# A change to a kernel

A Trainium2 kernel in raw Bass. Each change is traced through the code before it is run; then its result is given, and at the end why.

## The inputs

From the reference program:

~~~python
kernel_name = 'mk_macaron_d1_jaxref_r4_137a34'
_drawn_inputs = setup_inputs
def setup_inputs(seed: int=0):
    np.random.seed(seed)
    _w = jnp.asarray
    def _L0_attn_setup():
        import jax, jax.numpy as jnp
        import numpy as np
        B, N, C = (4, 1370, 256)
        H, DH = (16, C // 16)
        N_ROPE = 1369
        def _rotate_half(x):
            x1, x2 = jnp.split(x, 2, axis=-1)
            return jnp.concatenate([-x2, x1], axis=-1)
        def _rope_apply(x, sin, cos):
            return x * cos + _rotate_half(x) * sin
        key = jax.random.key(seed)
        ks = jax.random.split(key, 7)
        return {'x': jax.random.normal(ks[0], (B, N, C), dtype=jnp.float32), 'sin': jax.random.normal(ks[1], (N_ROPE, DH), dtype=jnp.float32), 'cos': jax.random.normal(ks[2], (N_ROPE, DH), dtype=jnp.float32), 'w_qkv': jax.random.normal(ks[3], (C, 3 * C), dtype=jnp.float32) * C ** (-0.5), 'b_qkv': jax.random.normal(ks[4], (3 * C,), dtype=jnp.float32) * 0.02, 'w_proj': jax.random.normal(ks[5], (C, C), dtype=jnp.float32) * C ** (-0.5), 'b_proj': jax.random.normal(ks[6], (C,), dtype=jnp.float32) * 0.02}
    _L0_attn_in = _L0_attn_setup()
    def _L0_ffn_setup():
        import jax, jax.numpy as jnp
        import numpy as np
        B, T, D, F_FF, E, TOP_K = (8, 512, 256, 1024, 8, 2)
        CAP_FACTOR = 1.25
        key = jax.random.key(seed)
        ks = jax.random.split(key, 7)
        s = 0.02
        return {'x': jax.random.normal(ks[0], (B, T, D), dtype=jnp.float32), 'w_router': jax.random.normal(ks[1], (D, E), dtype=jnp.float32) * s, 'b_router': jnp.zeros((E,), dtype=jnp.float32), 'w1': jax.random.normal(ks[2], (E, D, F_FF), dtype=jnp.float32) * s, 'b1': jnp.zeros((E, F_FF), dtype=jnp.float32), 'w2': jax.random.normal(ks[3], (E, F_FF, D), dtype=jnp.float32) * s, 'b2': jnp.zeros((E, D), dtype=jnp.float32)}
    _L0_ffn_in = _L0_ffn_setup()
    _d = {'L0_attn_x': _L0_attn_in['x'], 'L0_attn_sin': _L0_attn_in['sin'], 'L0_attn_cos': _L0_attn_in['cos'], 'L0_attn_w_qkv': _L0_attn_in['w_qkv'], 'L0_attn_b_qkv': _L0_attn_in['b_qkv'], 'L0_attn_w_proj': _L0_attn_in['w_proj'], 'L0_attn_b_proj': _L0_attn_in['b_proj'], 'L0_ffn_w_router': _L0_ffn_in['w_router'], 'L0_ffn_b_router': _L0_ffn_in['b_router'], 'L0_ffn_w1': _L0_ffn_in['w1'], 'L0_ffn_b1': _L0_ffn_in['b1'], 'L0_ffn_w2': _L0_ffn_in['w2'], 'L0_ffn_b2': _L0_ffn_in['b2']}
    _x0 = _d['L0_attn_x']
    _d['L0_attn_x'] = jax.random.normal(jax.random.fold_in(jax.random.key(seed), 1), (2, 2048, 256), dtype=_x0.dtype)
    del _x0
    return _d
def setup_inputs(seed=0):
    import zlib
    import numpy as np
    out = dict(_drawn_inputs(seed))
    spreads = {'L0_ffn_b_router': (0.0, 0.1), 'L0_ffn_b1': (0.0, 0.318), 'L0_ffn_b2': (0.0, 0.1)}
    factors = {}
    for name, (base, spread) in spreads.items():
        noise = np.random.default_rng([zlib.crc32(name.encode()), seed]).standard_normal(out[name].shape)
        drawn = base * np.exp(spread * noise) if base else spread * noise
        out[name] = jnp.asarray(drawn.astype(out[name].dtype))
    for name, factor in factors.items():
        out[name] = (out[name] * factor).astype(out[name].dtype)
    return out
~~~

## The kernel

This version passes the check below. Parts that the changes do not touch are left out, as marked.

~~~python
from contextlib import ExitStack
import concourse.bass as bass
from concourse import mybir
F32, F32R, BF16, I32 = mybir.dt.float32, mybir.dt.float32r, mybir.dt.bfloat16, mybir.dt.int32
ALU = mybir.AluOpType
ACT = mybir.ActivationFunctionType
AX = mybir.AxisListType
P = 128
B, T, D = 2, 2048, 256
N = B * T
KD = D // P
H, DH = 16, 16
HALF = DH // 2
N_ROPE = 1369
PREFIX = T - N_ROPE
# ... lines 16 to 18 left out
SLOT_TILES = CAP // P
TILES = N // P
CHUNK = 512
CT = CHUNK // P
NCH = N // CHUNK
BCH = T // CHUNK
# ... lines 25 to 27 left out
NH = B * H
KT = T // P
PARTS = 3
# ... lines 31 to 34 left out
FT = 4
HT = P // DH
HH = CAP // 2
def wait(eng, sem, value):
    if not isinstance(value, int) or value > 0:
        eng.wait_ge(sem, value)
def hold(eng, sem, value, passed):
    if not isinstance(value, int) or value > 0:
        eng.wait_ge(sem, value)
        eng.sem_inc(passed, 1)
# ... lines 45 to 48 left out
        self.eng, self.sem, self.base, self.n = eng, sem, 0, 0
    def add(self, ins):
        ins.then_inc(self.sem, 1)
        self.n += 1
# ... lines 53 to 58 left out
def pair_loop(eng, steps, head, body, pairs):
    head()
    at = steps.n if steps else 0
    body(0, False)
    per = steps.n - at if steps else 0
    with eng.Fori(1, pairs - 1) as i:
        if steps:
            steps.restart(i * per + at)
        body(i, False)
    if steps:
        steps.restart((pairs - 1) * per + at)
    body(pairs - 1, True)
def build(nc, x, sin, cos, w_qkv, b_qkv, w_proj, b_proj, w_router, b_router, w1, b1, w2, b2, out):
    ctx = ExitStack()
    def sem(name):
        return ctx.enter_context(nc.semaphore(name))
    def pair(name):
        return [sem(f"{name}{q}") for q in range(2)]
    def sb(scope, name, shape, dt=F32):
        return scope.enter_context(nc.sbuf_tensor(name, shape, dt))
    def ps(scope, name, shape, dt=F32):
        return scope.enter_context(nc.psum_tensor(name, shape, dt))
# ... lines 81 to 83 left out
    max_rows = nc.dram_tensor("max_rows", [2, P, PARTS * 32], BF16).ap()
    attn = nc.dram_tensor("attn", [NH * 32, T], F32).ap()
    rden = nc.dram_tensor("rden", [NH, T], F32).ap()
    with ctx:
# ... lines 88 to 93 left out
        before = sb(ctx, "before", [P, P], BF16)
# ... lines 95 to 100 left out
        wqk = sb(ctx, "wqk", [P, KD, FT * P])
        wv = sb(ctx, "wv", [P, KD, D])
        wp = sb(ctx, "wp", [P, KD, D])
        bqk = sb(ctx, "bqk", [P, FT])
# ... lines 105 to 107 left out
        cosT = sb(ctx, "cosT", [P, T])
        sinT = sb(ctx, "sinT", [P, T])
# ... lines 110 to 112 left out
        passed = [sem(f"passed_{e}") for e in ("dve", "pool", "sp")]
# ... lines 114 to 176 left out
        def prepare(scope):
            wq_nat = sb(scope, "wq_nat", [P, KD, 3 * D])
            tab = sb(scope, "tab", [P, 2, KT, DH])
# ... lines 180 to 185 left out
            def sync(sp):
                sp.dma_start(wq_nat[:], w_qkv.rearrange("(k p) f -> p k f", p=P)).then_inc(small_loaded, 16)
                sp.dma_start(wp[:], w_proj.rearrange("(k p) f -> p k f", p=P)).then_inc(small_loaded, 16)
                sp.dma_start(bv[:], b_qkv[:, 2 * D:3 * D].to_broadcast([P, D])).then_inc(small_loaded, 16)
                sp.dma_start(bp[:], b_proj.to_broadcast([P, D])).then_inc(small_loaded, 16)
                for f in range(FT):
                    for s in range(2):
                        src = b_qkv[0, f * P:(f + 1) * P].rearrange("(h s d) -> s h d", h=HT, s=2)[s]
                        sp.dma_start(bqk[s * 64:(s + 1) * 64, f:f + 1], src).then_inc(small_loaded, 16)
                sp.wait_ge(tab_set, 1)
                t0, p0 = PREFIX // P, PREFIX % P
                for n, src in enumerate((cos, sin)):
                    sp.dma_start(tab[p0:P, n, t0, :], src[0:P - p0, :]).then_inc(tab_loaded, 16)
                    sp.dma_start(tab[:, n, t0 + 1:KT, :],
                                 src[P - p0:N_ROPE, :].rearrange("(t p) d -> p t d", p=P)).then_inc(tab_loaded, 16)
            def gpsimd(pool):
                nc.gpsimd.memset(tab[:, 0], 1.0)
                nc.gpsimd.memset(tab[:, 1], 0.0).then_inc(tab_set, 1)
                pool.wait_ge(small_loaded, 16 * SMALL)
                for k in range(KD):
                    for f in range(FT):
                        dst = wqk[:, k, f * P:(f + 1) * P].rearrange("p (s h d) -> p s h d", s=2, h=HT)
                        src = wq_nat[:, k, f * P:(f + 1) * P].rearrange("p (h s d) -> p s h d", h=HT, s=2)
                        nc.gpsimd.tensor_copy(dst, src)
                nc.gpsimd.tensor_copy(wv[:], wq_nat[:, :, 2 * D:3 * D]).then_inc(weights_made, 1)
                pool.wait_ge(weights_made, 1)
            def vector(dve):
                dve.wait_ge(tab_loaded, 64)
                for g in range(8):
                    n, t0 = g // 4, 4 * (g % 4)
# ... lines 216 to 225 stand in the diff
                    pe.wait_ge(wide_made, g + 1)
                    if g >= 2:
                        pe.wait_ge(tab_written, g - 1)
                    for j in range(4):
                        last = nc.tensor.transpose(prep.banks[g % 2][:, j * P:(j + 1) * P], wide[:, g % 2, j, :], ident[:])
                    last.then_inc(wide_turned, 1)
            def scalar(act):
                for g in range(8):
                    act.wait_ge(wide_turned, g + 1)
                    dst = (cosT, sinT)[g // 4][:, (g % 4) * CHUNK:(g % 4 + 1) * CHUNK]
                    nc.scalar.activation(dst, prep.banks[g % 2], ACT.Copy).then_inc(tab_written, 1)
# ... lines 237 to 257 left out
        def norm_stats(nb, steps, c, q):
            for j in range(CT):
                ins = nc.vector.bn_stats(nb.st[q][:, j, :], nb.x[:, bass.ds(c * CT + j, 1), :].rearrange("p a d -> p (a d)"))
            steps.add(ins)
            steps.settle_alone(passed[0])
            for j in range(CT):
                ins = nc.vector.bn_aggr(nb.mv[q][:, j, :], nb.st[q][:, j, :])
            ins.then_inc(nb.stats, 1)
        def norm_rstd(pool, nb, c, q):
            hold(pool, nb.stats, c + 1, passed[1])
            nc.gpsimd.tensor_scalar(nb.ve[q][:], nb.mv[q][:, :, 1], EPS, None, ALU.add).then_inc(nb.ve_made, 1)
            pool.wait_ge(nb.ve_made, c + 1)
            nc.gpsimd.tensor_tensor(out=nb.rs[q][:], in0=nb.ve[q][:], in1=mhalf[:], op=ALU.pow).then_inc(nb.rstd, 1)
        def norm_apply(dve, nb, c, q):
            wait(dve, nb.turned, c - 1)
            dve.wait_ge(nb.stats, c + 1)
            dve.wait_ge(nb.rstd, c + 1)
            for j in range(CT):
                ins = nc.vector.tensor_scalar(nb.xn[q][:, j, :], nb.x[:, bass.ds(c * CT + j, 1), :].rearrange("p a d -> p (a d)"),
                                              nb.mv[q][:, j, 0:1], nb.rs[q][:, j:j + 1], ALU.subtract, ALU.mult)
            ins.then_inc(nb.normed, 1)
        def norm_turn(pe, nb, c, q):
            pe.wait_ge(nb.normed, c + 1)
            wait(pe, nb.xT_ready, c)
            for k in range(KD):
                for j in range(CT):
                    ins = nc.tensor.transpose(nb.pT[:, k, j * P:(j + 1) * P], nb.xn[q][:, j, k * P:(k + 1) * P], ident[:])
            ins.then_inc(nb.turned, 1)
# ... lines 286 to 295 stand in the diff
                rows = [sb(scope, f"rows{tag}{q}", [P, 2, CT, ROW]) for q in range(2)]
                lg = [sb(scope, f"lg{tag}{q}", [P, CT, NE]) for q in range(2)]
                l2 = [sb(scope, f"l2{tag}{q}", [P, CT, NE]) for q in range(2)]
# ... lines 299 to 313 left out
                gate = sb(scope, f"gate{tag}", [P, 2, CT])
                gsum = sb(scope, f"gsum{tag}", [P, 2, CT])
                dest = [sb(scope, f"dest{tag}{q}", [P, 2, CT], I32) for q in range(2)]
# ... lines 317 to 337 stand in the diff
                def _(sp):
                    if not project:
                        def load(c, q, n):
                            wait(sp, x_loaded[q], 16 * n)
                            sp.dma_start(XR[:, bass.ds(c * CT, CT), :],
                                         x[bass.ds(c * CHUNK, CHUNK), :].rearrange("(t p) d -> p t d", p=P)).then_inc(x_loaded[q], 16)
                        load(0, 0, 0)
                        load(1, 1, 0)
                        start.sync(sp)
                        with sp.Fori(1, NCH // 2) as i:
                            for q in range(2):
                                load(2 * i + q, q, i)
                        quarter = N // 4
                        for g in range(4):
                            sp.wait_ge(routed, 3 + g)
                            if g % 2 == 0:
                                load_weights(sp, g // 2, g // 2)
                            sp.dma_start(resid[m][g * quarter:(g + 1) * quarter, :],
# ... lines 356 to 377 stand in the diff
                        store(q)
                    sp.wait_ge(den_inv, 1)
                    sp.dma_start(reciprocals(1), den[:]).then_inc(rden_stored, 16)
                    sp.wait_ge(rden_stored, 16)
                    with sp.Fori(2, NCH // 2) as i:
                        for q in range(2):
                            load(i, q)
                            store(2 * i + q - 2)
                    for c in (NCH - 2, NCH - 1):
                        store(c)
                @block.tensor
                def _(pe):
                    def attend(c, q):
                        pe.wait_ge(o_made, c + 1)
                        wait(pe, x_ready, c)
                        for j in range(CT):
# ... lines 394 to 400 stand in the diff
                        for j in range(CT):
                            for k in range(KD):
                                ins = nc.tensor.matmul(pL[q][:, j, :], nb.xT[q][:, k, j * P:(j + 1) * P], wr[:, k, :],
                                                       start=(k == 0), stop=(k == KD - 1))
                        ins.then_inc(logits, 1)
# ... lines 406 to 413 left out
                    def head():
                        if project:
                            attend(0, 0)
                            attend(1, 1)
                        else:
                            start.tensor(pe)
                        norm_turn(pe, nb, 0, 0)
                        score(0, 0)
# ... lines 422 to 433 left out
                def _(act):
                    def evacuate(c, q):
                        wait(act, logits, c - 1)
                        norm_evacuate(act, nb, c, q)
                    def body(i, last):
                        for q in range(2):
# ... lines 440 to 446 left out
                            nc.scalar.activation(rows[q][:, :, :, 0:D], nb.xn[q][:].unsqueeze(1).to_broadcast([P, 2, CT, D]),
                                                 ACT.Copy).then_inc(row_copied, 1)
                    def head():
                        if not project:
                            start.scalar(act)
                        evacuate(0, 0)
                    pair_loop(act, None, head, body, NCH // 2)
                @block.gpsimd
                def _(pool):
# ... lines 456 to 468 left out
                    def head():
                        if not project:
                            start.gpsimd(pool)
                        norm_rstd(pool, nb, 0, 0)
                        norm_rstd(pool, nb, 1, 1)
                        pool.wait_ge(slots_ready, 16 * NE * (m + 1))
                    pair_loop(pool, None, head, body, NCH // 2)
                    for q in range(2):
                        pool.wait_ge(scattered[q], 128 * (NCH // 2))
                    pool.wait_ge(spare_ready, 32)
                @block.vector
                def _(dve):
# ... lines 481 to 494 stand in the diff
                        hold(dve, x_ready, c + 1, passed[0])
                    def bc(ap):
                        return ap.unsqueeze(2).to_broadcast([P, CT, NE])
                    def choose(c, q):
                        dve.wait_ge(logits, c + 1)
                        steps.add(nc.vector.tensor_tensor(out=lg[q][:], in0=pL[q],
                                                          in1=br[:].unsqueeze(1).to_broadcast([P, CT, NE]), op=ALU.add))
# ... lines 502 to 519 left out
                        nc.vector.tensor_tensor(out=less[q][:, :, NE], in0=top[q][:, 1, :], in1=top[q][:, 0, :],
                                                op=ALU.subtract).then_inc(less_made, 1)
                    def place(c, q, n):
# ... lines 523 to 545 left out
                        wait(dve, scattered[q], 128 * n)
# ... lines 547 to 555 left out
                        nc.vector.tensor_tensor(out=rows[q][:, :, :, D], in0=gate[:],
                                                in1=gsum[:, 1, :].unsqueeze(1).to_broadcast([P, 2, CT]),
                                                op=ALU.mult).then_inc(routed, 1)
                    def normalise(c, q):
                        wait(dve, row_copied, c - 1)
                        norm_apply(dve, nb, c, q)
                    def head():
                        steps.add(nc.vector.memset(seen[0][:], 0.0))
                        steps.add(nc.vector.memset(seen_b[0][:], 0.0))
# ... lines 565 to 574 stand in the diff
                    def body(i, last):
                        for q in range(2):
                            c = 2 * i + q
                            if project and not last:
                                divide(c + 2, q, i + 1)
                            if not (last and q):
# ... lines 581 to 590 left out
        def experts(m):
            tag = f"e{m}"
            with ExitStack() as scope:
                prep = prepare(scope) if m == 0 else None
                XE = [sb(scope, f"XE{tag}{q}", [P, SLOT_TILES, ROW]) for q in range(2)]
                XT = [sb(scope, f"XT{tag}{p}", [P, KD, CAP], F32R) for p in ("hi", "lo")]
                W1s = [sb(scope, f"W1s{tag}{p}", [P, KD, FF], F32R) for p in ("hi", "lo")]
                W2s = [sb(scope, f"W2s{tag}{p}", [P, KF, D], F32R) for p in ("hi", "lo")]
                hid = [sb(scope, f"hid{tag}{p}", [P, KF, CAP], F32R) for p in ("hi", "lo")]
# ... lines 600 to 610 left out
                o_made, o_out, y_made = sem(f"o_made{tag}"), sem(f"o_out{tag}"), sem(f"y_made{tag}")
# ... lines 612 to 618 left out
                NG = len(GROUPS)
# ... lines 620 to 641 left out
                def _(pe):
                    def turn(e, q, n, g0, g1):
                        pe.wait_ge(x_in[q], 16 * (n + 1))
                        for g in range(g0, g1):
                            a, b = GROUPS[g]
                            wait(pe, x_out, NG * e + g - 1)
                            for j in range(a, b):
                                for k in range(KD):
                                    ins = nc.tensor.transpose(pX[:, (NG * q + g) % 2, k, (j - a) * P:(j - a + 1) * P],
# ... lines 651 to 714 left out
                def _(dve):
                    def evacuate(e, q):
                        for g, (a, b) in enumerate(GROUPS):
                            dve.wait_ge(x_turned, NG * e + g + 1)
                            wait(dve, h_made, KF * e)
                            src = pX[:, (NG * q + g) % 2, :, 0:(b - a) * P]
                            high = XT[0][:, :, a * P:b * P]
                            nc.vector.tensor_copy(high, src).then_inc(xt_hi, 1)
                            dve.wait_ge(xt_hi, NG * e + g + 1)
                            nc.vector.tensor_tensor(out=XT[1][:, :, a * P:b * P], in0=src, in1=high, op=ALU.subtract).then_inc(x_out, 1)
# ... lines 725 to 742 left out
                    def head():
                        low1(0, 0)
                        evacuate(0, 0)
# ... lines 746 to 761 left out
                def _(pool):
# ... lines 763 to 765 left out
                    def low2(e, q):
                        pool.wait_ge(w2_hi, e + 1)
                        nc.gpsimd.tensor_tensor(out=W2s[1][:], in0=W2[q][:], in1=W2s[0][:], op=ALU.subtract).then_inc(w2_lo, 1)
                    def body(i, last):
                        for q in range(2):
                            e = 2 * i + q
                            low2(e, q)
                            wait(pool, added, 16 * SLOT_TILES * e)
# ... lines 774 to 780 left out
        def load_parts(sp, n, dq, dk, sm):
            for s in range(2):
                at = 0
                for part, copies in ((0, 3), (1, 2), (2, 1)):
# ... lines 785 to 789 left out
                    sp.dma_start(dq[rows, :], qs.unsqueeze(0).to_broadcast([copies, HALF, T])).then_inc(sm, 16)
                    sp.dma_start(dk[rows, :], ks[0]).then_inc(sm, 16)
                    at += copies
        def qkv(VA, XR, mq0, mk0, m_loaded):
            with ExitStack() as scope:
                nb = norm_buffers(scope, "q", XR)
                RING = 4
                LAG = 2
                ta = [sb(scope, f"ta{r}", [P, CHUNK]) for r in range(2)]
# ... lines 799 to 815 stand in the diff
                        wait(sp, x_loaded[q], 16 * n)
                        sp.dma_start(XR[:, bass.ds(c * CT, CT), :],
                                     resid[0][bass.ds(c * CHUNK, CHUNK), :].rearrange("(t p) d -> p t d", p=P)).then_inc(x_loaded[q], 16)
                    for q in range(2):
                        load(q, q, 0)
                    with sp.Fori(1, NCH // 2) as i:
                        for q in range(2):
                            load(2 * i + q, q, i)
                    def store(i, k0, k1):
                        for k in range(k0, k1):
                            q, f = divmod(k, FT)
                            sp.wait_ge(low, ITEMS * i + k + 1)
                            sp.wait_ge(mid, ITEMS * i + k + 1)
# ... lines 829 to 843 stand in the diff
                        norm_turn(pe, nb, c, q)
                    def body(i, last):
                        for q in range(2):
                            c = 2 * i + q
                            pe.wait_ge(nb.xT_ready, c + 1)
# ... lines 849 to 857 stand in the diff
                                    continue
                                g = f - 1
                                wait(pe, v_out, 2 * c + g - 1)
                                for j in range(2):
                                    for k in range(KD):
                                        t = 2 * g + j
                                        ins = nc.tensor.matmul(pV[:, g, j, :], nb.xT[q][:, k, t * P:(t + 1) * P], wv[:, k, :],
                                                               start=(k == 0), stop=(k == KD - 1))
                                ins.then_inc(v_made, 1)
                    pair_loop(pe, None, lambda: turn(0, 0), body, NCH // 2)
                @block.scalar
                def _(act):
# ... lines 870 to 915 stand in the diff
                def _(dve):
                    steps = Steps(dve, steps_sem)
# ... lines 918 to 944 stand in the diff
                            q, f = divmod(k, FT)
                            c = 2 * i + q
# ... lines 947 to 968 stand in the diff
                eq = [sb(scope, f"eq{q}", [MROWS, T], BF16) for q in range(2)]
                ek = [sb(scope, f"ek{q}", [MROWS, T], BF16) for q in range(2)]
                RING = 4
                pt = [sb(scope, f"pt{r}", [P, T]) for r in range(RING)]
# ... lines 973 to 989 left out
                scored, exped, summed, o_out = sem("scored"), sem("expeda"), sem("summeda"), sem("o_outa")
                v_ready, bias_added = sem("v_ready"), sem("bias_added")
                den_loaded, den_inv, den_stored = sem("den_loaded0"), sem("den_inv0"), sem("den_stored0")
# ... lines 993 to 1018 left out
                def _(sp):
                    def max_to_rows(h, q):
# ... lines 1021 to 1023 left out
                        src = max_rows[q].rearrange("(b j) (a i) -> a j b i", b=4, a=PARTS)[:, 0:KT]
                        for a in range(PARTS):
                            sp.dma_start(eq[q][QROWS + a:QROWS + a + 1, :].rearrange("o (j b i) -> o j b i", j=KT, b=4),
                                         src[a:a + 1]).then_inc(m_rows[q], 16)
                    def body(n, q):
# ... lines 1029 to 1035 left out
                        else:
                            if exists(n + 1):
                                wait(sp, scored, HALFS * n)
# ... lines 1039 to 1041 left out
                        if isinstance(n, int) and n == NH - 4:
                            for r in range(2):
                                sp.wait_ge(o_stored[r], 16 * H // 2)
                            sp.dma_start(den[:], denominators(0)).then_inc(den_loaded, 16)
                        if isinstance(n, int) and n == NH - 2:
                            sp.wait_ge(den_inv, 1)
                            sp.dma_start(reciprocals(0), den[:]).then_inc(den_stored, 16)
                        if exists(n + 1):
                            max_to_rows(n + 1, 1 - q)
                            if exists(n + 3):
                                sp.wait_ge(m_reduced, MS * (n + 2))
                                load_parts(sp, n + 3, mq[1 - q], mk[1 - q], m_loaded[1 - q])
                    def store(h, q):
# ... lines 1055 to 1064 stand in the diff
                        if t == 0 and j0 == 0:
                            pe.wait_ge(m_loaded[q], 192 * ((h - q) // 2 + 1 if isinstance(h, int) else h // 2 + 1))
                        for j in range(j0, j1):
                            s = 4 * t + j
                            wait(pe, m_reduced, MS * h + (s - MB + 1 if s else 0))
                            nc.tensor.matmul(pM[:, s % MB, :], mq[q][:, t * P:(t + 1) * P], mk[q][:, j * CHUNK:(j + 1) * CHUNK],
                                             start=True, stop=True).then_inc(m_scored, 1)
                    def scores(n, u, g, q):
                        wait(pe, exped, HALFS * n + 2 * u + g - 1)
                        for j in range(2):
                            ins = nc.tensor.matmul(pS[:, g, j, :], ek[q][:, u * P:(u + 1) * P],
                                                   eq[q][:, (2 * g + j) * CHUNK:(2 * g + j + 1) * CHUNK], start=True, stop=True)
                        ins.then_inc(scored, 1)
                    def values(n, u, q):
                        pe.wait_ge(exped, HALFS * n + 2 * u + 2)
                        if u == 0:
                            pe.wait_ge(v_ready, n + 1)
                            wait(pe, o_out, n)
                        for j in range(4):
                            ins = nc.tensor.matmul(pO[32 * j:32 * (j + 1), :], vh[q][:, u, :], pt[u % RING][:, j * CHUNK:(j + 1) * CHUNK],
                                                   start=(u == 0), stop=(u == KT - 1))
                        ins.then_inc(summed, 1)
# ... lines 1087 to 1116 left out
                def _(act):
                    def evacuate(h, q, uses):
                        act.wait_ge(summed, KT * (h + 1))
                        wait(act, o_stored[q], 16 * uses)
                        nc.scalar.activation(oe[q][:], pO[:], ACT.Copy).then_inc(o_out, 1)
# ... lines 1122 to 1162 left out
                def _(pool):
# ... lines 1164 to 1182 left out
                    def body(n, q):
                        if exists(n + 1):
                            hold(pool, summed, KT * n, passed[1])
                            b = (n + 1) // H
                            h0 = ((n + 1) % H) * DH
                            src = VA[:, bass.ds(b * KT, KT), bass.ds(h0, DH)]
                            nc.gpsimd.tensor_copy(vh[1 - q][:, :, 0:DH], src).then_inc(v_ready, 1)
                            split_maxima(n + 1)
                        if not (isinstance(n, int) and n < 0):
                            xs = XR[:, bass.ds(n, 1), :].rearrange("p a d -> p (a d)")
# ... lines 1193 to 1195 left out
        with ExitStack() as scope:
            XR = sb(scope, "XR0", [P, TILES, D])
            route(0, False, XR, setup(scope))
# ... lines 1199 to 1212 stand in the diff
def kernel(**inputs):
    import numpy as np
    import concourse.bacc as bacc
# ... lines 1216 to 1229 left out
~~~

## The check

Each version is built for the chip and then run in the instruction-level simulator with its race detector on. The run must end, and the outputs must be finite and agree with the reference within bounds. A version can fail by a data race, a semaphore race, a deadlock, NaN or inf, wrong values, a read of memory that it has not written, or a refusal by the build. The simulator fills memory that was never written with NaN and refuses most reads of bytes that still belong to an earlier tile.

## Change 1, to the kernel above

~~~diff
--- before.py
+++ after.py
@@ -216,10 +216,9 @@
                     if g >= 2:
                         dve.wait_ge(wide_turned, g - 1)
                     for s in range(2):
-                        src = s if n == 0 else 1 - s
-                        src = tab[:, n, t0:t0 + 4, src * HALF:(src + 1) * HALF].unsqueeze(2).to_broadcast([P, 4, HT, HALF])
+                        src = tab[:, n, t0:t0 + 4, s * HALF:(s + 1) * HALF].unsqueeze(2).to_broadcast([P, 4, HT, HALF])
                         dst = wide[:, g % 2, :, s * 64:(s + 1) * 64].rearrange("p t (h d) -> p t h d", h=HT)
-                        last = nc.vector.tensor_scalar(dst, src, -1.0 if n == 1 and s == 1 else 1.0, None, ALU.mult)
+                        last = nc.vector.tensor_scalar(dst, src, -1.0 if n == 1 and s == 0 else 1.0, None, ALU.mult)
                     last.then_inc(wide_made, 1)
             def tensor(pe):
                 for g in range(8):
@@ -286,10 +285,18 @@
         def norm_evacuate(act, nb, c, q):
             act.wait_ge(nb.turned, c + 1)
             nc.scalar.activation(nb.xT[q][:], nb.pT[:], ACT.Copy).then_inc(nb.xT_ready, 1)
+        def load_sums(sp, i, q, num, rcp, o_loaded):
+            b, qc = i // 2, 2 * (i % 2) + q
+            for k in range(KD):
+                h0 = b * H + k * HT
+                src = attn[bass.ds(h0 * 32, HT * 32), bass.ds(qc * CHUNK, CHUNK)]
+                sp.dma_start(num[q][:, k], src.rearrange("(h r) t -> h r t", r=32)[:, 0:DH, :]).then_inc(o_loaded[q], 16)
+                src = rden[bass.ds(h0, HT), bass.ds(qc * CHUNK, CHUNK)]
+                sp.dma_start(rcp[q][:, k], src.unsqueeze(1).to_broadcast([HT, DH, CHUNK])).then_inc(o_loaded[q], 16)
         def bank_pair(scope, name):
             banks = ps(scope, name, [P, 2, CHUNK])
             return [banks[:, q, 0:CT * NE].rearrange("p (j e) -> p j e", j=CT) for q in range(2)]
-        def route(m, project, XR, start=None):
+        def route(m, project, XR, start=None, num=None, rcp=None, o_loaded=None):
             tag = f"r{m}"
             with ExitStack() as scope:
                 nb = norm_buffers(scope, tag, XR)
@@ -317,21 +324,19 @@
                 pL = bank_pair(scope, f"pL{tag}")
                 pP = bank_pair(scope, f"pP{tag}")
                 steps_sem = sem(f"dve_steps{tag}")
-                x_loaded = pair(f"x_loaded{tag}")
                 row_copied, logits = sem(f"row_copied{tag}"), sem(f"logits{tag}")
                 masked, prefixed = sem(f"masked{tag}"), sem(f"prefixed{tag}")
                 less_made, exped = sem(f"less_made{tag}"), sem(f"exped{tag}")
                 routed, scattered = sem(f"routed{tag}"), pair(f"scattered{tag}")
-                x_ready, x_stored = sem(f"x_ready{tag}"), sem(f"x_stored{tag}")
                 if project:
-                    num = [sb(scope, f"num{q}", [P, KD, CHUNK]) for q in range(2)]
-                    rcp = [sb(scope, f"rcp{q}", [P, KD, CHUNK]) for q in range(2)]
+                    x_ready, x_stored = sem("x_ready"), sem("x_stored")
                     onT = [sb(scope, f"onT{q}", [P, KD, CHUNK]) for q in range(2)]
                     den = sb(scope, "den1", [P, H * T // P])
                     pY = ps(scope, "pY", [P, 2, 2, D])
                     den_loaded, den_inv, rden_stored = sem("den_loaded"), sem("den_inv"), sem("rden_stored")
-                    o_loaded, o_made, projected = pair("o_loaded"), sem("o_made"), sem("projected")
+                    o_made, projected = sem("o_made"), sem("projected")
                 if not project:
+                    x_loaded = pair("x_loaded")
                     start.bank = nb.pT[:, 0, 0:NE * KF]
                 block = scope.enter_context(nc.Block())
                 @block.sync
@@ -356,22 +361,13 @@
                                          x[g * quarter:(g + 1) * quarter, :]).then_inc(resid_ready[m], 16)
                         return
                     def load(i, q):
-                        if not isinstance(i, int) or i > 0:
-                            hold(sp, o_made, 2 * i + q - 1, passed[2])
-                        b, qc = i // 2, 2 * (i % 2) + q
-                        for k in range(KD):
-                            h0 = b * H + k * HT
-                            src = attn[bass.ds(h0 * 32, HT * 32), bass.ds(qc * CHUNK, CHUNK)]
-                            sp.dma_start(num[q][:, k, :], src.rearrange("(h r) t -> h r t", r=32)[:, 0:DH, :]).then_inc(o_loaded[q], 16)
-                            src = rden[bass.ds(h0, HT), bass.ds(qc * CHUNK, CHUNK)]
-                            sp.dma_start(rcp[q][:, k, :], src.unsqueeze(1).to_broadcast([HT, DH, CHUNK])).then_inc(o_loaded[q], 16)
+                        hold(sp, o_made, 2 * i + q - 1, passed[2])
+                        load_sums(sp, i, q, num, rcp, o_loaded)
                     def store(c):
                         sp.wait_ge(x_ready, c + 1)
                         sp.dma_start(resid[m][bass.ds(c * CHUNK, CHUNK), :].rearrange("(t p) d -> p t d", p=P),
                                      XR[:, bass.ds(c * CT, CT), :]).then_inc(x_stored, 16)
                         hold(sp, x_stored, 16 * (c + 1), passed[2])
-                    load(0, 0)
-                    load(0, 1)
                     sp.dma_start(den[:], denominators(1)).then_inc(den_loaded, 16)
                     for q in range(2):
                         load(1, q)
@@ -394,7 +390,8 @@
                             for k in range(KD):
                                 ins = nc.tensor.matmul(pY[:, j // 2, j % 2, :], onT[q][:, k, j * P:(j + 1) * P], wp[:, k, :],
                                                        start=(k == 0), stop=(k == KD - 1))
-                        ins.then_inc(projected, 1)
+                            if j % 2:
+                                ins.then_inc(projected, 1)
                     def score(c, q):
                         pe.wait_ge(nb.xT_ready, c + 1)
                         wait(pe, masked, c - 1)
@@ -481,14 +478,14 @@
                     steps = Steps(dve, steps_sem)
                     def divide(c, q, n):
                         dve.wait_ge(o_loaded[q], 64 * (n + 1))
-                        wait(dve, projected, c - 1)
-                        nc.vector.tensor_tensor(out=onT[q][:], in0=num[q][:], in1=rcp[q][:], op=ALU.mult).then_inc(o_made, 1)
+                        wait(dve, projected, 2 * (c - 1))
+                        nc.vector.tensor_tensor(out=onT[q][:], in0=num[q], in1=rcp[q], op=ALU.mult).then_inc(o_made, 1)
                     def residual(c, q, n):
                         if not project:
                             hold(dve, x_loaded[q], 16 * (n + 1), passed[0])
                             return
-                        dve.wait_ge(projected, c + 1)
                         for g in range(2):
+                            dve.wait_ge(projected, 2 * c + g + 1)
                             xs = XR[:, bass.ds(c * CT + 2 * g, 2), :]
                             ins = nc.vector.tensor_tensor(out=xs, in0=pY[:, g], in1=xs, op=ALU.add)
                         ins.then_inc(x_ready, 1)
@@ -565,10 +562,11 @@
                         if project:
                             divide(0, 0, 0)
                             divide(1, 1, 0)
-                        for c in range(2):
-                            residual(c, c, 0)
-                            norm_stats(nb, steps, c, c)
+                        residual(0, 0, 0)
+                        norm_stats(nb, steps, 0, 0)
+                        residual(1, 1, 0)
                         normalise(0, 0)
+                        norm_stats(nb, steps, 1, 1)
                         if not project:
                             dve.wait_ge(consts, CONSTS)
                             dve.wait_ge(start.first_loaded, 48)
@@ -799,17 +797,20 @@
                 tb = [sb(scope, f"tb{r}", [P, CHUNK]) for r in range(2)]
                 tr = [sb(scope, f"tr{r}", [P, CHUNK]) for r in range(RING)]
                 rem = [sb(scope, f"rem{r}", [P, CHUNK]) for r in range(RING)]
-                spl = [sb(scope, f"spl{r}", [P, PARTS, CHUNK], BF16) for r in range(RING)]
-                pQ = ps(scope, "pQ", [P, 2, CHUNK])
+                rot = [sb(scope, f"rot{r}", [P, CHUNK]) for r in range(2)]
+                ITEMS = 2 * FT
+                spl = [sb(scope, f"spl{k}", [P, PARTS, CHUNK], BF16) for k in range(ITEMS)]
+                QB = FT
+                pQ = ps(scope, "pQ", [P, QB, CHUNK])
                 pV = ps(scope, "pV", [P, 2, 2, D])
                 steps_sem = sem("dve_stepsq")
                 x_loaded = pair("x_loadedq")
                 q_made, q_read, summed = sem("q_made"), sem("q_read"), sem("summed")
                 hi, rem_made, mid, low = sem("hi"), sem("rem_made"), sem("mid"), sem("low")
                 v_made, v_out = sem("v_made"), sem("v_out")
-                stored = [sem(f"parts_stored{r}") for r in range(RING)]
+                rotated, tb_made = sem("rotated"), sem("tb_made")
+                stored = [sem(f"parts_stored{k}") for k in range(ITEMS)]
                 block = scope.enter_context(nc.Block())
-                ITEMS = 2 * FT
                 @block.sync
                 def _(sp):
                     def load(c, q, n):
@@ -829,15 +830,15 @@
                             b, qc = i // 2, 2 * (i % 2) + q
                             base = (b * FT + f) * PARTS * P
                             dst = qk_parts[bass.ds(base, PARTS * P), bass.ds(qc * CHUNK, CHUNK)].rearrange("(a p) t -> p a t", a=PARTS)
-                            sp.dma_start(dst, spl[k % RING][:]).then_inc(stored[k % RING], 16)
+                            sp.dma_start(dst, spl[k][:]).then_inc(stored[k], 16)
                     with sp.Fori(0, NCH // 2 - 1) as i:
                         store(i, 0, ITEMS)
-                    for r in range(RING):
-                        sp.wait_ge(stored[r], 16 * (ITEMS // RING) * (NCH // 2 - 1))
+                    for k in range(ITEMS):
+                        sp.wait_ge(stored[k], 16 * (NCH // 2 - 1))
                     load_parts(sp, 0, mq0, mk0, m_loaded[0])
                     store(NCH // 2 - 1, 0, ITEMS)
-                    for r in range(RING):
-                        sp.wait_ge(stored[r], 16 * (ITEMS // RING) * (NCH // 2))
+                    for k in range(ITEMS):
+                        sp.wait_ge(stored[k], 16 * (NCH // 2))
                 @block.tensor
                 def _(pe):
                     def turn(c, q):
@@ -849,9 +850,9 @@
                             for f in range(FT):
                                 if f == 3 and not (last and q):
                                     turn(c + 1, 1 - q)
-                                wait(pe, q_read, FT * c + f - 1)
+                                wait(pe, q_read, FT * c + f - QB + 1)
                                 for k in range(KD):
-                                    ins = nc.tensor.matmul(pQ[:, f % 2, :], wqk[:, k, f * P:(f + 1) * P], nb.xT[q][:, k, :],
+                                    ins = nc.tensor.matmul(pQ[:, f, :], wqk[:, k, f * P:(f + 1) * P], nb.xT[q][:, k, :],
                                                            start=(k == 0), stop=(k == KD - 1))
                                 ins.then_inc(q_made, 1)
                                 if f not in (1, 2):
@@ -870,46 +871,66 @@
                     def evacuate(c, q):
                         wait(act, q_made, FT * (c - 1))
                         norm_evacuate(act, nb, c, q)
-                    def high(n, r, uses):
+                    def rotate(n, k):
+                        f = k % FT
+                        act.wait_ge(q_made, n + 1)
+                        wait(act, tb_made, n - 1)
+                        for a, b in ((0, 64), (64, 0)):
+                            ins = nc.scalar.activation(rot[k % 2][a:a + 64, :], pQ[b:b + 64, f, :], ACT.Identity,
+                                                       bias=bqk[b:b + 64, f:f + 1])
+                        ins.then_inc(rotated, 1)
+                    def high(n, k, i):
                         act.wait_ge(summed, n + 1)
-                        wait(act, stored[r], 16 * uses)
-                        nc.scalar.activation(spl[r][:, 0, :], tr[r][:], ACT.Copy).then_inc(hi, 1)
-                    def middle(n, r):
+                        wait(act, stored[k], 16 * i)
+                        nc.scalar.activation(spl[k][:, 0, :], tr[k % RING][:], ACT.Copy).then_inc(hi, 1)
+                    def middle(n, k):
                         act.wait_ge(rem_made, n + 1)
-                        nc.scalar.activation(spl[r][:, 1, :], rem[r][:], ACT.Copy).then_inc(mid, 1)
+                        nc.scalar.activation(spl[k][:, 1, :], rem[k % RING][:], ACT.Copy).then_inc(mid, 1)
                     def body(i, last):
                         for k in range(ITEMS):
                             n = ITEMS * i + k
                             if k % FT == 3 and not (last and k >= FT):
                                 evacuate(2 * i + k // FT + 1, 1 - k // FT)
-                            high(n, k % RING, 2 * i + k // RING)
+                            if not (last and k == ITEMS - 1):
+                                rotate(n + 1, k + 1)
+                            high(n, k, i)
                             if not (isinstance(i, int) and i == 0 and k < LAG):
-                                middle(n - LAG, (k - LAG) % RING)
-                    pair_loop(act, None, lambda: evacuate(0, 0), body, NCH // 2)
+                                middle(n - LAG, (k - LAG) % ITEMS)
+                    def head():
+                        evacuate(0, 0)
+                        rotate(0, 0)
+                    pair_loop(act, None, head, body, NCH // 2)
                     total = ITEMS * (NCH // 2)
                     for n in range(total - LAG, total):
-                        middle(n, n % RING)
+                        middle(n, n % ITEMS)
                 @block.gpsimd
                 def _(pool):
-                    def add(n, k):
-                        pool.wait_ge(q_read, n + 1)
-                        wait(pool, rem_made, n - RING + 1)
-                        nc.gpsimd.tensor_tensor(out=tr[k % RING][:], in0=ta[k % 2][:], in1=tb[k % 2][:], op=ALU.add).then_inc(summed, 1)
-                    def lowest(n, r):
+                    def times_sin(n, k, qc):
+                        hold(pool, rotated, n + 1, passed[1])
+                        hold(pool, summed, n - 1, passed[1])
+                        nc.gpsimd.tensor_tensor(out=tb[k % 2][:], in0=rot[k % 2][:], in1=sinT[:, bass.ds(qc * CHUNK, CHUNK)],
+                                                op=ALU.mult).then_inc(tb_made, 1)
+                    def lowest(n, k):
                         pool.wait_ge(mid, n + 1)
-                        nc.gpsimd.tensor_tensor(out=spl[r][:, 2, :], in0=rem[r][:], in1=spl[r][:, 1, :], op=ALU.subtract).then_inc(low, 1)
+                        nc.gpsimd.tensor_tensor(out=spl[k][:, 2, :], in0=rem[k % RING][:], in1=spl[k][:, 1, :],
+                                                op=ALU.subtract).then_inc(low, 1)
                     def body(i, last):
                         for k in range(ITEMS):
                             n = ITEMS * i + k
                             if k % FT == 0 and not (last and k >= FT):
                                 norm_rstd(pool, nb, 2 * i + k // FT + 1, 1 - k // FT)
-                            add(n, k)
+                            if not (last and k == ITEMS - 1):
+                                c = 2 * i + (k + 1) // FT
+                                times_sin(n + 1, k + 1, c % BCH)
                             if not (isinstance(i, int) and i == 0 and k < LAG + 1):
-                                lowest(n - LAG - 1, (k - LAG - 1) % RING)
-                    pair_loop(pool, None, lambda: norm_rstd(pool, nb, 0, 0), body, NCH // 2)
+                                lowest(n - LAG - 1, (k - LAG - 1) % ITEMS)
+                    def head():
+                        norm_rstd(pool, nb, 0, 0)
+                        times_sin(0, 0, 0)
+                    pair_loop(pool, None, head, body, NCH // 2)
                     total = ITEMS * (NCH // 2)
                     for n in range(total - LAG - 1, total):
-                        lowest(n, n % RING)
+                        lowest(n, n % ITEMS)
                     pool.wait_ge(nb.normed, NCH)
                     pool.wait_ge(low, total)
                 @block.vector
@@ -918,27 +939,27 @@
                     def stats(c, q, n):
                         hold(dve, x_loaded[q], 16 * (n + 1), passed[0])
                         norm_stats(nb, steps, c, q)
-                    def rope(n, k, qc):
+                    def times_cos(n, k, qc):
                         f = k % FT
-                        dve.wait_ge(q_made, n + 1)
+                        dve.wait_ge(rotated, n + 1)
                         wait(dve, summed, n - 1)
-                        cs = cosT[:, bass.ds(qc * CHUNK, CHUNK)]
-                        sn = sinT[:, bass.ds(qc * CHUNK, CHUNK)]
-                        nc.vector.scalar_tensor_tensor(out=ta[k % 2][:], in0=pQ[:, f % 2, :], scalar=bqk[:, f:f + 1], in1=cs,
-                                                       op0=ALU.add, op1=ALU.mult)
-                        for a, b in ((0, 64), (64, 0)):
-                            ins = nc.vector.scalar_tensor_tensor(out=tb[k % 2][a:a + 64, :], in0=pQ[b:b + 64, f % 2, :],
-                                                                 scalar=bqk[b:b + 64, f:f + 1], in1=sn[b:b + 64, :],
-                                                                 op0=ALU.add, op1=ALU.mult)
-                        ins.then_inc(q_read, 1)
+                        nc.vector.scalar_tensor_tensor(out=ta[k % 2][:], in0=pQ[:, f, :], scalar=bqk[:, f:f + 1],
+                                                       in1=cosT[:, bass.ds(qc * CHUNK, CHUNK)], op0=ALU.add, op1=ALU.mult).then_inc(q_read, 1)
+                    def add(n, r):
+                        dve.wait_ge(tb_made, n + 1)
+                        dve.wait_ge(q_read, n + 1)
+                        wait(dve, rem_made, n - RING + 1)
+                        nc.vector.tensor_tensor(out=tr[r][:], in0=ta[r % 2][:], in1=tb[r % 2][:], op=ALU.add).then_inc(summed, 1)
                     def remainder(n, r):
                         dve.wait_ge(hi, n + 1)
                         wait(dve, low, n - RING + 1)
-                        nc.vector.tensor_tensor(out=rem[r][:], in0=tr[r][:], in1=spl[r][:, 0, :], op=ALU.subtract).then_inc(rem_made, 1)
+                        nc.vector.tensor_tensor(out=rem[r % RING][:], in0=tr[r % RING][:], in1=spl[r][:, 0, :],
+                                                op=ALU.subtract).then_inc(rem_made, 1)
                     def head():
                         stats(0, 0, 0)
                         stats(1, 1, 0)
                         norm_apply(dve, nb, 0, 0)
+                        times_cos(0, 0, 0)
                     def body(i, last):
                         for k in range(ITEMS):
                             n = ITEMS * i + k
@@ -947,22 +968,24 @@
                             more = not (last and q)
                             if f == 3 and not last:
                                 stats(c + 2, q, i + 1)
-                            rope(n, k, 2 * (i % 2) + q)
-                            if f == 1 and more:
-                                norm_apply(dve, nb, c + 1, 1 - q)
-                            if not (isinstance(i, int) and i == 0 and k < LAG):
-                                remainder(n - LAG, (k - LAG) % RING)
                             if f in (1, 2):
                                 g = f - 1
                                 dve.wait_ge(v_made, 2 * c + g + 1)
                                 nc.vector.tensor_tensor(out=VA[:, bass.ds(c * CT + 2 * g, 2), :], in0=pV[:, g],
                                                         in1=bv[:].unsqueeze(1).to_broadcast([P, 2, D]), op=ALU.add).then_inc(v_out, 1)
+                            if not (last and k == ITEMS - 1):
+                                times_cos(n + 1, k + 1, (2 * i + (k + 1) // FT) % BCH)
+                            add(n, k % RING)
+                            if f == 1 and more:
+                                norm_apply(dve, nb, c + 1, 1 - q)
+                            if not (isinstance(i, int) and i == 0 and k < LAG):
+                                remainder(n - LAG, (k - LAG) % ITEMS)
                     pair_loop(dve, steps, head, body, NCH // 2)
                     total = ITEMS * (NCH // 2)
                     for n in range(total - LAG, total):
-                        remainder(n, n % RING)
+                        remainder(n, n % ITEMS)
                     dve.wait_ge(v_out, 2 * NCH)
-        def attention(VA, XR, mq0, mk0, m_loaded):
+        def attention(VA, XR, mq0, mk0, m_loaded, num, rcp, o_loaded):
             with ExitStack() as scope:
                 mq = [mq0, sb(scope, "mq1", [QROWS, T], BF16)]
                 mk = [mk0, sb(scope, "mk1", [QROWS, T], BF16)]
@@ -1055,10 +1078,12 @@
                         sp.wait_ge(o_out, h + 1)
                         sp.dma_start(attn[bass.ds(h * 32, 32), :].rearrange("r (j t) -> j r t", j=4), oe[q][:]).then_inc(o_stored[q], 16)
                     run(sp, body)
+                    sp.wait_ge(den_stored, 16)
+                    for q in range(2):
+                        load_sums(sp, 0, q, num, rcp, o_loaded)
                     store(NH - 1, 1)
                     for q in range(2):
                         sp.wait_ge(o_stored[q], 16 * NH // 2)
-                    sp.wait_ge(den_stored, 16)
                 @block.tensor
                 def _(pe):
                     def maxima(h, t, q, j0, j1):
@@ -1199,14 +1224,17 @@
         experts(0)
         with ExitStack() as scope:
             XR = sb(scope, "XR1", [P, TILES, D])
+            num, rcp = ([t[:, q * KD * CHUNK:(q + 1) * KD * CHUNK].rearrange("p (k t) -> p k t", k=KD) for q in range(2)]
+                        for t in (cosT, sinT))
+            o_loaded = pair("o_loaded")
             with ExitStack() as inner:
                 VA = sb(inner, "VA", [P, TILES, D])
                 mq0 = sb(inner, "mq0", [QROWS, T], BF16)
                 mk0 = sb(inner, "mk0", [QROWS, T], BF16)
                 m_loaded = pair("m_loaded")
                 qkv(VA, XR, mq0, mk0, m_loaded)
-                attention(VA, XR, mq0, mk0, m_loaded)
-            route(1, True, XR)
+                attention(VA, XR, mq0, mk0, m_loaded, num, rcp, o_loaded)
+            route(1, True, XR, None, num, rcp, o_loaded)
         experts(1)
 _INS = ["L0_attn_x", "L0_attn_sin", "L0_attn_cos", "L0_attn_w_qkv", "L0_attn_b_qkv", "L0_attn_w_proj", "L0_attn_b_proj",
         "L0_ffn_w_router", "L0_ffn_b_router", "L0_ffn_w1", "L0_ffn_b1", "L0_ffn_w2", "L0_ffn_b2"]
~~~

### Trace

1. Hunks in order.
- Sine table: unswapped source halves, minus sign moved to `s == 0`; touches `wide`, `sinT`.
- `load_sums` is new: DMAs from `attn` and `rden` into `num`, `rcp`, counted in `o_loaded`. `route` takes those three as parameters.
- `route` semaphores: `x_loaded` only without project; `x_ready`, `x_stored` only with it.
- `load` holds always; the two `load(0, q)` calls go.
- `projected` counts twice a chunk; `divide` and `residual` follow.
- Head order: `normalise(0, 0)` before the second `norm_stats`.
- `qkv`: `rot` ring of 2, eight `spl` and `stored`, `pQ` of 4 banks, semaphores `rotated` and `tb_made`; ACT rotates, GpSimd multiplies by sine, VectorE multiplies by cosine and adds.
- Attention's SP tail issues `load_sums(sp, 0, q, ...)`; `num` and `rcp` become views of `cosT` and `sinT`.

2. Is the rotation right? The reference wants -x2·sin in the first half and x1·sin in the second. `rot[k % 2][a:a + 64, :]` takes `pQ[b:b + 64, f, :]` plus `bqk[b:b + 64]`, so partitions 0-63 hold x2 + b and 64-127 hold x1 + b. The table now has -sin[0:8] at `s == 0` and +sin[8:16] at `s == 1`. The product matches the reference. The bias is a per-partition operand on the input's partitions; ACT may read PSUM and write SBUF, both fp32, starting at 0 or 64. Legal.

3. PSUM. `pQ` is 4 × 512 × 4 bytes a partition, 4 banks; `pV` 2; `nb.pT`, by its `[:, k, j * P...]` indexing, 2. That makes 8 of 8. `route` with project already fills 8 (`pT`, `pL`, `pP`, `pY`), so no PSUM tensor stands outside. It fits exactly.

4. Can PE overwrite a `pQ` bank still being read? Item n = FT*c+f uses bank n % 4, last used by n-4. PE waits `q_read` >= n-3, the count reached by the `times_cos` of item n-4. That instruction waited `rotated` >= n-3, so ACT's read finished first. This also keeps ACT and VectorE from sharing a bank: rotate(n+1) is in another bank than times_cos(n), and ACT cannot reach item n+4 in the same bank before PE has refilled it. The Trainium skill's PSUM page counts a collision per bank and quadrant; none is left here.

5. The small rings.
- `rot[n % 2]`: rotate(n) waits `tb_made` >= n-1, which is times_sin(n-2), its only reader.
- `tb[n % 2]`: times_sin(n) holds `summed` >= n-1, i.e. add(n-2).
- `ta[n % 2]`: times_cos(n) waits the same count; add(n) waits `q_read` >= n+1 and `tb_made` >= n+1.
- `tr[n % 4]`: add(n) waits `rem_made` >= n-3; remainder(n-4) itself waited `hi`, so ACT's read is over.
- `rem[n % 4]`: remainder(n) waits `low` >= n-3; lowest waits `mid`.
- With k+1 = 8 the indices give f = 0, slot 0, c = 2i+2, all agreeing with n+1 = 8i+8. `c % BCH` is at most 3, so the table slice ends at 2048.

6. `spl[k]`: high waits `stored[k]` >= 16*i; at i=0 none, at i=3 48. The store waits `low` and `mid` at 8i+k+1, and `mid` implies `rem_made` and `hi`. SP waits 48 on all eight after trips 0..2, before the i=3 stores exist, then 64. Batch 0 is i = 0 and 1, so `load_parts(sp, 0, ...)` reads finished rows. `(k - LAG) % ITEMS` at k=0 is 6, and 6 % 4 = 2 equals (8i-2) % 4.

7. Deadlock in `qkv`? First trip:
- ACT: rotate(0), then rotate(1), high(0), rotate(2), high(1), rotate(3).
- VectorE: cos(0), cos(1), add(0); at k=1 V group 0, cos(2), add(1), norm_apply(1).
- rotate(3) needs `q_made` 4, which PE gives after turn(1), needing `normed` 2, which VectorE gives at k=1 after cos(2) (`rotated` 3, issued before) and add(1) (`tb_made` 2, GpSimd k=0). No loop.
- At k=3 ACT evacuates chunk 1, then rotate(4) needs `q_made` 5; PE needs `xT_ready` 2 (just given) and `q_read` 1.
- VectorE's k=2 V wait needs `v_made` 2; PE gives it after f=2, before turn(1).
- GpSimd's lowest(0) at k=3 needs `mid` 1, from ACT k=2.

8. A middle trip, i=1, n=8: high needs `stored[0]` 16, so `low` 1, GpSimd item 3, long past. VectorE remainder(8) at n=10 needs `low` 5, that is lowest(4) at GpSimd item 7. Last trip: k=7 skips rotate, sine and cosine on all three engines together; add(31) runs, and the tails finish items 30 and 31 (29 to 31 on GpSimd). Counts end at 32 everywhere.

9. Does the evacuation of chunk c wait for all of chunk c-2's readers of `xT`? `q_made` >= FT*(c-1) covers f=3 of c-2, and V's matmuls come at f=1, 2, earlier in PE's program-ordered matmuls. Covered.

10. Early loads. `load_sums(sp, 0, q, ...)` reads heads 0..15 of `attn`. SP waited `o_stored[r]` >= 128 at n = NH-4, eight stores per parity, and the evacuation waits order each store behind the one before. `rden` for batch 0 is written by the DMA counted in `den_stored`, waited to 16 just ahead. The destination, `cosT` and `sinT`, was last read in `qkv`, an earlier Block; its exit separates them, as memory reuse between scopes requires. Whether the omitted attention lines use the tables cannot be seen; nothing printed does.

11. `route` 1: four DMAs give 64 on `o_loaded[q]`; divide waits 64*(n+1). Chunk c reloads after `o_made` >= c-1, the divide of c-2. load(1, q) is still batch 0; batch 1 comes after `rden_stored`. Views are [P, 2, 512], 1024 columns each, disjoint for q. No circular wait: divide(0) and divide(1) need only attention's loads.

12. `projected`: j=1 and j=3 raise it, one bank of `pY` each. residual g waits 2c+g+1, so bank 0 is read while PE fills bank 1; PE returns only after `x_ready` c. onT reuse: 2(c-1) is the end of chunk c-2. Consistent.

13. Head order: `normalise(0, 0)` needs `rstd` 1, which needs `stats` 1 only; GpSimd takes chunk 0 first. `mv[1]`, `st[1]` are separate. No stall.

14. Space in `qkv`: growth is 12 KiB of `spl` and 4 of `rot`; the printed buffers sum near 148 KiB, below about 208. Semaphores grow by about two net; the total cannot be formed from the printed lines.

15. Weighing: no printed line leaves a fault. The riskiest access is ACT's second read of `pQ` against PE's refill, closed by `dve.wait_ge(rotated, n + 1)` ahead of `q_read`; next is the aliasing of `cosT`, closed by the Block boundary and `o_loaded`. The forecast is a pass, with the omitted users of renamed semaphores as the remaining doubt.

Verdict before the run: it passes the check (chance of passing: 86 in 100).

### Result

The version passed the check.

## Why change 1 passed

A near version failed with a data race:

~~~text
PsumBankConflict: PSUM bank conflict (core 0): Activation READ(pQ) and the earlier DVE READ(pQ) both use PSUM bank 2, partitions 64-95, and nothing orders them: the earlier instruction is DVE instruction #679 and engine Activation is only synchronized with DVE instructions through #678.
[cut]
~~~

From that version to this one (the hunks that bear on the fault; 3 others are left out):

~~~diff
--- before.py
+++ after.py
@@ -850,8 +851,7 @@
                                 if f == 3 and not (last and q):
                                     turn(c + 1, 1 - q)
-                                wait(pe, q_read, FT * c + f - 1)
-                                wait(pe, rotated, FT * c + f - 1)
+                                wait(pe, q_read, FT * c + f - QB + 1)
                                 for k in range(KD):
-                                    ins = nc.tensor.matmul(pQ[:, f % 2, :], wqk[:, k, f * P:(f + 1) * P], nb.xT[q][:, k, :],
+                                    ins = nc.tensor.matmul(pQ[:, f, :], wqk[:, k, f * P:(f + 1) * P], nb.xT[q][:, k, :],
                                                            start=(k == 0), stop=(k == KD - 1))
                                 ins.then_inc(q_made, 1)
@@ -942,7 +942,7 @@
                     def times_cos(n, k, qc):
                         f = k % FT
-                        dve.wait_ge(q_made, n + 1)
+                        dve.wait_ge(rotated, n + 1)
                         wait(dve, summed, n - 1)
-                        nc.vector.scalar_tensor_tensor(out=ta[k % 2][:], in0=pQ[:, f % 2, :], scalar=bqk[:, f:f + 1],
+                        nc.vector.scalar_tensor_tensor(out=ta[k % 2][:], in0=pQ[:, f, :], scalar=bqk[:, f:f + 1],
                                                        in1=cosT[:, bass.ds(qc * CHUNK, CHUNK)], op0=ALU.add, op1=ALU.mult).then_inc(q_read, 1)
                     def add(n, r):
~~~

This change makes ScalarE a second reader of `pQ`: `rotate` reads the bank of item n, and `times_cos` on VectorE reads it too. The PSUM page forbids two engines in one bank and quadrant at once, reads included; the message enforces the same rule.

The near version let both start on `q_made`: `rotate` waits `act.wait_ge(q_made, n + 1)`, and `times_cos` had `dve.wait_ge(q_made, n + 1)`. Nothing ordered them. Its PE waits on `q_read` and `rotated` already separated item n from n-2, the previous user of that bank, so the clashing pair is very likely one item's two reads. Partitions 64-95 fit the first half of `rotate`, which reads `pQ[b:b + 64]` with b = 64; #679 is likely that `times_cos`.

Here `dve.wait_ge(rotated, n + 1)` puts the VectorE read after ScalarE's. For the next use of the bank, `wait(pe, q_read, FT * c + f - QB + 1)` is n-3, the count raised by `times_cos` of n-4. Because that instruction followed `rotated`, this wait covers both readers, so the separate PE wait on `rotated` could go. In the kernel before the change only VectorE read `pQ`.

On a chip. No chip run of this version is shown, and a pass in the simulator leaves that open.

The trace in hindsight. The forecast was right. Step 4 decided it: it derives n-3, ties `times_cos` to `rotated`, and states that this keeps ScalarE and VectorE out of one bank. Step 15 ranks the PE refill as the riskiest access; the near run broke at the clash of the two readers instead, and step 4 had closed that as well. 

Among the steps resting on left-out lines: 3 (the allocation of `nb.pT`), 10 (whether omitted attention lines use the tables), 13 (the allocation of `nb.mv` and `nb.st`) and 14 (the space sum and the semaphore total). The pass settles for the simulator that space and semaphores fit and that reusing `cosT` and `sinT` for `num` and `rcp` is ordered.

To carry over. When a second engine starts reading a PSUM bank, check that the two reads of the same item are ordered against each other, besides checking that the refill waits for both; two readers waiting on one producer's semaphore are unordered.
